# A change to a kernel

A Trainium2 kernel in raw Bass. Each change is traced through the code before it is run; then its result is given, and at the end why.

## The inputs

From the reference program:

~~~python
kernel_name = 'mk_adj_ffn_d4_adj_256_16a8cf'
~~~

The reference program's inputs, by name, type and shape:

~~~text
x: float32 [2708, 256]
adj: float32 [2708, 2708]
L0_gnn_W: float32 [256, 512]
L0_ffn_router_w: float32 [32, 256]
L0_ffn_router_b: float32 [32]
L0_ffn_W1: float32 [32, 256, 64]
L0_ffn_b1: float32 [32, 64]
L0_ffn_W2: float32 [32, 64, 256]
L0_ffn_b2: float32 [32, 256]
L1_gnn_W1: float32 [256, 256]
L1_gnn_b1: float32 [256]
L1_gnn_W2: float32 [256, 256]
L1_gnn_b2: float32 [256]
L1_gnn_W3: float32 [256, 256]
L1_gnn_b3: float32 [256]
L1_gnn_g1: float32 [256]
L1_gnn_be1: float32 [256]
L1_gnn_g2: float32 [256]
L1_gnn_be2: float32 [256]
L1_gnn_g3: float32 [256]
L1_gnn_be3: float32 [256]
L1_ffn_gate_w: float32 [256, 8]
L1_ffn_gate_b: float32 [8]
L1_ffn_W1: float32 [8, 256, 512]
L1_ffn_b1: float32 [8, 512]
L1_ffn_W2: float32 [8, 512, 256]
L1_ffn_b2: float32 [8, 256]
L2_gnn_W_proj: float32 [256, 256]
L2_gnn_b_proj: float32 [256]
L2_gnn_W_gcn: float32 [256, 256]
L2_gnn_b_gcn: float32 [256]
L2_ffn_Wg: float32 [256, 8]
L2_ffn_bg: float32 [8]
L2_ffn_bias: float32 [8]
L2_ffn_W1: float32 [8, 256, 512]
L2_ffn_b1: float32 [8, 512]
L2_ffn_W2: float32 [8, 512, 256]
L2_ffn_b2: float32 [8, 256]
L3_gnn_Wm: float32 [256, 256]
L3_gnn_al: float32 [64]
L3_gnn_ar: float32 [64]
L3_ffn_sW1: float32 [256, 256]
L3_ffn_sb1: float32 [256]
L3_ffn_sW2: float32 [256, 128]
L3_ffn_sb2: float32 [128]
L3_ffn_sW3: float32 [128, 256]
L3_ffn_sb3: float32 [256]
L3_ffn_eW1: float32 [4, 256, 128]
L3_ffn_eb1: float32 [4, 128]
L3_ffn_eW2: float32 [4, 128, 64]
L3_ffn_eb2: float32 [4, 64]
L3_ffn_eW3: float32 [4, 64, 256]
L3_ffn_eb3: float32 [4, 256]
L3_ffn_gW: float32 [256, 4]
L3_ffn_gb: float32 [4]
~~~

## The kernel

This version passes the check below. Parts that the changes do not touch are left out, as marked.

~~~python
from contextlib import ExitStack
import numpy as np
import concourse.bass as bass
from concourse import mybir
F32 = mybir.dt.float32
F16 = mybir.dt.float16
ALU = mybir.AluOpType
ACT = mybir.ActivationFunctionType
AX = mybir.AxisListType
N = 2708
D = 256
P = 128
KT = -(-N // P)
NP = KT * P
FT = D // P
CH = 6
CW = 452
NC = CH * CW
# ... lines 19 to 23 left out
HEADS, HF = 4, 64
THIRD = 2 * CW
# ... lines 26 to 31 left out
E1, H1 = 8, 512
# ... lines 33 to 54 left out
ST = 512
SLOT = KT * P
HS = D + 2
def build(nc, io):
    ctx = ExitStack()
    with ctx:
        def sb(name, shape, dt=F32):
            return ctx.enter_context(nc.sbuf_tensor(name, shape, dt))
        def sem(name):
# ... lines 64 to 66 left out
        XX = sb("XX", [P, KT * D])
        R2 = sb("R2", [P, KT * (HS + D) // 2])
        BIG = sb("BIG", [P, 7 * SLOT + 2048])
        YG = 7 * SLOT
        x = X1[:, :].rearrange("p (t d) -> p t d", t=KT)
        nrow = X2[:, :].rearrange("p (t d) -> p t d", t=KT)
        xT = X2[:, :].rearrange("p (f n) -> p f n", f=FT)
        XH = XX[:, 0:NP].bitcast(F16).rearrange("p (f n) -> p f n", f=FT)
        XL = XX[:, NP:2 * NP].bitcast(F16).rearrange("p (f n) -> p f n", f=FT)
# ... lines 76 to 79 left out
        def pslot(u):
            return BIG[:, u * SLOT:(u + 1) * SLOT].bitcast(F16).rearrange("p (h k c) -> p h k c", h=2, k=KT)
        def aslot(u):
            return BIG[:, u * SLOT:(u + 1) * SLOT].rearrange("p (k c) -> p k c", k=KT)
        wstage = BIG[:, YG:YG + 2048].rearrange("p (u n) -> p u n", u=4)
        yg1 = BIG[:, YG:YG + 1024].rearrange("p (u n) -> p u n", u=4)
        yg2 = BIG[:, YG:YG + 2048].rearrange("p (u a n) -> p u a n", u=4, a=2)
        gbe = BIG[:, YG:YG + 1536].rearrange("p (l w n) -> p l w n", l=3, w=2)
# ... lines 88 to 93 stand in the diff
        many = sb("many", [1, 1], I32)
        many_f = sb("many_f", [P, 4])
        cnt = sb("cnt", [P, KT])
# ... lines 97 to 105 left out
        b2h = sb("b2h", [P, 4, D], F16)
        b2l = sb("b2l", [P, 4, D], F16)
# ... lines 108 to 138 left out
        gm = sb("gm", [P, 2, HEADS])
# ... lines 140 to 144 left out
        xt = sb("xt", [P, 4, 4, P], F16)
        row = sb("row", [P, 3, 2 * D], F16)
        meanf = yln[:, 0, 0:P]
        ps = ctx.enter_context(nc.psum_tensor("ps", [P, 8, 512], F32))
        scratch = nc.dram_tensor("adj_split", (KT, P, 2, KT, P), F16).ap()
# ... lines 150 to 153 left out
        later = nc.dram_tensor("experts_split", (2, 2, P, 4 * E1 * H1), F16).ap()
# ... lines 155 to 166 left out
        def work(at, n, dt=F32):
# ... lines 168 to 172 left out
        hh = work(2560, 512, F16).rearrange("p (u t n) -> p u t n", u=2, t=4)
        hl = work(3072, 512, F16).rearrange("p (u t n) -> p u t n", u=2, t=4)
        yo = work(3584, 1024).rearrange("p (u n) -> p u n", u=4)
# ... lines 176 to 179 left out
        def dyn(start, size):
            return slice(start, start + size) if isinstance(start, int) else bass.DynSlice(start, size)
        sems, counts = {}, {}
        class Stage:
# ... lines 184 to 194 left out
            def at(self, n):
                return self.base[n]
            def end(self, n):
                return self[n], self.base[n] + self.totals[n]
            def wait(self, eng, n, count):
                if count > 0:
                    eng.wait_ge(self[n], self.base[n] + count)
        class Own:
            def __init__(self, name):
                self.sem, self.n = sem(name), 0
            def inc(self, op):
                op.then_inc(self.sem, 1)
                self.n += 1
                return self.n
        dv, ac, po = Own("dve_own"), Own("act_own"), Own("pool_own")
# ... lines 210 to 223 left out
        LC.done = [(LC["ld"], 16 * len(small)), (LC["v"], CONST_DVE)]
# ... lines 225 to 242 left out
        def const_dve(v):
            v.wait_ge(LC["ld"], 16 * len(small))
            v.wait_ge(LC["p"], 3)
            v.tensor_copy(rowh[:, :], rowsf[:, :]).then_inc(LC["v"], 1)
            v.tensor_copy(b2h[:, :, :].rearrange("p a b -> p (a b)"), b2f[:, :]).then_inc(LC["v"], 1)
# ... lines 248 to 253 left out
            v.tensor_tensor(rowl[:, :], rowsf[:, :], rowh[:, :], ALU.subtract).then_inc(LC["v"], 1)
            v.tensor_tensor(b2l[:, :, :].rearrange("p a b -> p (a b)"), b2f[:, :],
                            b2h[:, :, :].rearrange("p a b -> p (a b)"), ALU.subtract).then_inc(LC["v"], 1)
            v.tensor_scalar(padm[:, :], pos1[:, :], float(LAST), None, ALU.is_le).then_inc(LC["v"], 1)
            v.tensor_scalar(padbig[:, :], pos1[:, :], float(LAST), 16384.0, ALU.is_gt, ALU.mult).then_inc(LC["v"], 1)
# ... lines 259 to 269 stand in the diff
                return slice(b * self.width, (b + 1) * self.width)
            def sp(self, sp):
                for b in range(self.n):
                    m = self.base + b
                    if m >= 4:
                        sp.wait_ge(WS["lo"], m - 3)
                    sp.dma_start(wstage[:, m % 4, 0:self.width], self.src[:, self.at(b)]).then_inc(WS[f"ld{m % 4}"], 16)
# ... lines 277 to 283 stand in the diff
                    m = self.base + b
                    pool.wait_ge(WS["hi"], m + 1)
                    pool.tensor_tensor(self.lo[:, self.at(b)], wstage[:, m % 4, 0:self.width], self.hi[:, self.at(b)],
                                       ALU.subtract).then_inc(WS["lo"], 1)
        def fsplit(n):
            return BIG[:, 0:n // 2].bitcast(F16), BIG[:, n // 2:n].bitcast(F16)
        class FromMemory:
            def __init__(self, i, hi, lo, n):
                self.i, self.parts, self.n, self.done = i, (hi, lo), n, []
            def sp(self, sp, sem):
                for c in range(4):
                    at = slice(c * self.n // 4, (c + 1) * self.n // 4)
                    for h in range(2):
                        sp.dma_start(self.parts[h][:, at], later[self.i - 1, h, :, at]).then_inc(sem, 16)
            def act(self, act, first=0, last=None):
                pass
            def pool(self, pool):
                pass
# ... lines 302 to 320 stand in the diff
                    sp.dma_start(later[0, :, :, self.at(b)].rearrange("h p n -> p h n"), self.cut[:, b % 4, :, :])\
# ... lines 322 to 336 stand in the diff
        F = {0: Weights(io["f0"], *fsplit(NF[0]), NF[0] // ST, ST)}
        W[1] = Weights(io["w1"], WH, WLo, 4, WB)
        LATER = LaterWeights()
        for i in (1, 2):
            F[i] = FromMemory(i, *fsplit(NF[i]), NF[i])
            W[i + 1] = Weights(io[f"w{i + 1}"], WH, WLo, 4, WB)
        def stats(v, src, q):
            return dv.inc(v.bn_stats(bst[:, q, :], src))
        def aggregate(v, q):
            return v.bn_aggr(mvt[:, q, :], bst[:, q, :])
        def root_act(act, q, n, s):
            k = ac.inc(act.activation(nrt[:, 5, q:q + n], mvt[:, q:q + n, 1], ACT.Ln, bias=eps[:, 0:1]))
            act.wait_ge(ac.sem, k)
            act.activation(nrt[:, 0, q:q + n], nrt[:, 5, q:q + n], ACT.Exp, scale=-0.5).then_inc(s["le"], 1)
        def root_pool(pool, q, n, s):
            k = po.inc(pool.tensor_scalar(nrt[:, 5, q:q + n], mvt[:, q:q + n, 1], LN_EPS, None, ALU.add))
            pool.wait_ge(po.sem, k)
            pool.tensor_tensor(nrt[:, 0, q:q + n], nrt[:, 5, q:q + n], mhalf[:, 0:n], ALU.pow).then_inc(s["le"], 1)
        def newton(v, q, n, last=True):
            r = nrt[:, 0, q:q + n]
            k = dv.inc(v.scalar_tensor_tensor(nrt[:, 1, q:q + n], mvt[:, q:q + n, 1], LN_EPS, r, ALU.add, ALU.mult))
            v.wait_ge(dv.sem, k)
            k = dv.inc(v.scalar_tensor_tensor(nrt[:, 2, q:q + n], nrt[:, 1, q:q + n], -0.5, r, ALU.mult, ALU.mult))
            v.wait_ge(dv.sem, k)
            op = v.scalar_tensor_tensor(nrt[:, 3, q:q + n], nrt[:, 2, q:q + n], 1.5, r, ALU.add, ALU.mult)
            if not last:
                return op
            v.wait_ge(dv.sem, dv.inc(op))
            return v.scalar_tensor_tensor(nrt[:, 4, q:q + n], mvt[:, q:q + n, 0], -1.0, nrt[:, 3, q:q + n],
                                          ALU.mult, ALU.mult)
# ... lines 367 to 405 left out
        class S0:
            def __init__(self):
                self.st = Stage("seq", tx=PR, xe=PR, ag=PR, le=PR, rs=PR, y=PR, t=PR, xh=PR, xl=PR, mm=PR, xa=PR,
                                hh=PR, hl=PR)
# ... lines 410 to 482 left out
                        v.tensor_tensor(x[:, pair(j), :], x[:, pair(j), :], ps[:, b:b + 2, 0:D], ALU.add).then_inc(s["xa"], 1)
# ... lines 484 to 601 left out
        class C1:
            GR = -(-PR // 2)
# ... lines 604 to 724 left out
        class C2:
            SPREAD = [(c, h) for c in range(2) for h in range(HEADS)]
# ... lines 727 to 803 left out
                        act.activation(self.columns(xT, j), self.tile(j % 2), ACT.Copy).then_inc(s["xe"], 1)
                        s.wait(act, "t", j + 1)
                        act.activation(self.columns(XH, j), self.tile(2 + j % 2), ACT.Copy).then_inc(s["xh"], 1)
# ... lines 807 to 836 left out
        class Rows:
# ... lines 838 to 840 left out
            def totals():
                return dict(rs=KT, y=KT, rh=KT, rl=KT, xv=KT, lg=KT, **{f"sr{u}": 16 * len(range(u, KT, 3)) for u in range(3)})
# ... lines 843 to 861 left out
            def high(self, act, s, t, turned):
                s.wait(act, "rs", t + 1)
                act.activation(yln[:, t % 4, :], x[:, t, :], ACT.Identity, bias=nrt[:, 4, t % 4:t % 4 + 1],
                               scale=nrt[:, 3, t % 4:t % 4 + 1]).then_inc(s["y"], 1)
                if t >= 3:
                    s.wait(act, f"sr{t % 3}", 16 * (t // 3))
                    s.wait(act, "t", turned + t - 2)
                s.wait(act, "y", t + 1)
                act.activation(row[:, t % 3, 0:D], yln[:, t % 4, :], ACT.Copy).then_inc(s["rh"], 1)
            def low(self, v, s, t):
                s.wait(v, "rh", t + 1)
                v.tensor_tensor(row[:, t % 3, D:2 * D], yln[:, t % 4, :], row[:, t % 3, 0:D], ALU.subtract).then_inc(s["rl"], 1)
            def away(self, act, s, t, turned):
                s.wait(act, "t", turned + t + 1)
                s.wait(act, "lg", t - 3)
                act.activation(xt[:, t % 4, :, :].rearrange("p q c -> p (q c)"), ps[:, 2 + t % 2, 0:D].bitcast(F16), ACT.Copy)\
                   .then_inc(s["xv"], 1)
                act.dma_start(xrows[t * P:(t + 1) * P, :], row[:, t % 3, :]).then_inc(s[f"sr{t % 3}"], 16)
        def statistics(v, s, t, q):
            k = stats(v, x[:, t, :], q)
            v.wait_ge(dv.sem, k)
            aggregate(v, q).then_inc(s["ag"], 1)
# ... lines 884 to 887 left out
        class P0:
            def __init__(self, flow):
                self.rows = Rows(E0, 4 * D, ["router_b"])
                self.st = Stage("seq", **{f"d{4 + u}": 16 * len(range(u, KT, 3)) for u in range(3)},
                                **{f"w{u}": 16 * len(range(u, KT, 4)) for u in range(4)},
                                hi=KT, lo=KT, used=KT, ev=KT, ag=KT, le=KT, t=KT, zp=1, **Rows.totals())
# ... lines 894 to 898 left out
            def load(self, sp, t):
                s = self.st
                dst = aslot(4 + t % 3)
                cols = min(P, NC - t * P)
                src = io["adjT"].rearrange("(k p) i -> p k i", p=P)[:, :, t * P:t * P + cols]
                sp.dma_start(dst[:, :, 0:cols], src).then_inc(s[f"d{4 + t % 3}"], 16)
# ... lines 905 to 911 left out
            def pe(self, pe):
                s, rows = self.st, self.rows
# ... lines 914 to 930 left out
            def act(self, act):
                s, rows = self.st, self.rows
# ... lines 933 to 951 left out
            def dve(self, v):
                s, rows = self.st, self.rows
                def split(t):
                    s.wait(v, "hi", t + 1)
                    v.tensor_tensor(pslot(t % 4)[:, 1], aslot(4 + t % 3), pslot(t % 4)[:, 0], ALU.subtract).then_inc(s["lo"], 1)
# ... lines 957 to 970 left out
                for t in range(KT + 1):
# ... lines 972 to 974 left out
                    if t >= 1:
                        s.wait(v, "le", t)
                        newton(v, (t - 1) % 4, 1).then_inc(s["rs"], 1)
                    if t + 2 < KT:
                        split(t + 2)
                    if t >= 1:
                        rows.low(v, s, t - 1)
        class P1:
            def __init__(self, flow, free, kept):
                self.rows = Rows(E1, 6 * D, ["gate_b"])
# ... lines 985 to 1008 stand in the diff
            def pe(self, pe):
                s, rows, T3 = self.st, self.rows, 3 * KT
                def vectors():
                    s.wait(pe, "dg", 14)
                    for i in range(3):
# ... lines 1014 to 1016 left out
                        mm.then_inc(s["gm"], 1)
                    for q in range(2):
                        mm = pe.matmul(ps[:, 4, q * P:(q + 1) * P], onesf[:, :], diag[:, 12 + q, :], start=True, stop=True)
                    mm.then_inc(s["gm"], 1)
                def turn(m):
                    s.wait(pe, "ny", m + 1)
                    s.wait(pe, "xl", m - 1)
# ... lines 1024 to 1036 left out
                for n in range(T3):
# ... lines 1038 to 1042 left out
                    for k in range(KT):
                        if n == 0 and k % 2 == 0:
                            self.flow.st.wait(pe, "hl", k // 2 + 1)
                        if n == 0 and k == 21:
                            vectors()
                        m = n - 1
                        if 0 <= m < 2 * KT and k == 14:
                            turn(m)
                        if 0 <= m < 2 * KT and k == 19:
# ... lines 1052 to 1065 stand in the diff
                s, rows = self.st, self.rows
                def raw(m):
                    s.wait(act, "used", m + 1)
                    s.wait(act, "ev", m - 1)
                    act.activation(etmp[:, m % 2, :], ps[:, m % 2, 0:D], ACT.Relu, scale=dinv[:, m % KT:m % KT + 1])\
                       .then_inc(s["e1"], 1)
                def right(m):
                    t, h = m % KT, self.H[m // KT + 1][0]
                    s.wait(act, "mm", m + 1)
                    act.activation(h[:, t, 0:D], ps[:, 4 + m % 2, 0:D], ACT.Identity, scale=dinv[:, t:t + 1]).then_inc(s["hh"], 1)
                def turned(m):
                    s.wait(act, "t", m + 1)
                    s.wait(act, "mm", m - 3)
                    act.activation(xt[:, m % 4, 0:2, :], ps[:, 2 + m % 2, 0:D].rearrange("p (f c) -> p f c", f=FT), ACT.Copy)\
                       .then_inc(s["xh"], 1)
                for i in range(3):
                    s.wait(act, "gm", i + 1)
# ... lines 1083 to 1111 stand in the diff
                s, rows = self.st, self.rows
                names = [("g1", "be1"), ("g2", "be2"), ("g3", "be3")]
                q = 0
                for c in [n for two in names for n in two] + ["b_gcn"]:
                    for f in range(FT):
                        a = _COLS[c] + f
                        v.tensor_scalar(diag[:, q, :], ident[:, :], cols[:, a:a + 1], None, ALU.mult).then_inc(s["dg"], 1)
                        q += 1
                s.wait(v, "gb", 4)
                dv.inc(v.tensor_tensor(bgl[:, :], ps[0:1, 4, 0:D], bgh[:, :], ALU.subtract))
                def add(m):
                    t = m % KT
                    s.wait(v, "e1", m + 1)
                    v.tensor_tensor(nrow[:, t, :], nrow[:, t, :], etmp[:, m % 2, :], ALU.add).then_inc(s["ev"], 1)
                    s.wait(v, "ev", m + 1)
                def right(m):
                    t, (h, l) = m % KT, self.H[m // KT + 1]
                    s.wait(v, "hh", m + 1)
                    v.scalar_tensor_tensor(l[:, t, :], ps[:, 4 + m % 2, 0:D], dinv[:, t:t + 1], h[:, t, 0:D], ALU.mult, ALU.subtract)\
                     .then_inc(s["hl"], 1)
                def norm(m, q):
                    t, i = m % KT, m // KT
                    k = dv.inc(v.scalar_tensor_tensor(yln[:, t % 4, :], nrow[:, t, :], mvt[:, q, 0:1], gbe[:, i, 0, :],
                                                      ALU.subtract, ALU.mult))
                    v.wait_ge(dv.sem, k)
                    return v.scalar_tensor_tensor(nrow[:, t, :], yln[:, t % 4, :], nrt[:, 3, q:q + 1], gbe[:, i, 1, :],
                                                  ALU.mult, ALU.add)
                def count(c):
# ... lines 1140 to 1175 stand in the diff
                self.st = Stage("seq", **{f"d{4 + u}": 16 * len(range(u, KT, 3)) for u in range(3)}, r=KT, th=KT, zp=1,
                                hi=KT, lo=KT, used=KT, ev=KT, ag=KT, le=KT, t=KT, **Rows.totals())
                self.flow, self.free, self.top = flow, free, top
                self.done = [self.st.end(n) for n in ("sr0", "sr1", "sr2", "lg")]
                self.freed = [self.st.end("used")]
# ... lines 1181 to 1193 left out
            def pe(self, pe):
                s, rows = self.st, self.rows
# ... lines 1196 to 1221 left out
            def act(self, act):
                s, rows = self.st, self.rows
# ... lines 1224 to 1240 left out
            def dve(self, v):
                s, rows = self.st, self.rows
# ... lines 1243 to 1250 left out
                    v.tensor_tensor(pslot(t % 4)[:, 1], aslot(4 + t % 3), pslot(t % 4)[:, 0], ALU.subtract).then_inc(s["lo"], 1)
# ... lines 1252 to 1272 left out
        class Route:
# ... lines 1274 to 1285 left out
            def sp(self, sp):
                for s, v in self.prod.freed:
                    sp.wait_ge(s, v)
                if self.i:
# ... lines 1290 to 1296 stand in the diff
                F[self.i].pool(pool)
            def pe(self, pe):
                s, E = self.st, self.E
# ... lines 1300 to 1306 left out
                J = self.J
# ... lines 1308 to 1334 left out
            def dve(self, v):
                s, E, A, J = self.st, self.E, self.A, self.J
# ... lines 1337 to 1420 left out
                high, low = (hl16[:, i, 0:A * KT] for i in range(2))
# ... lines 1422 to 1455 left out
        class Degrees:
# ... lines 1457 to 1462 left out
            def dve(self, v):
# ... lines 1464 to 1467 left out
                v.wait_ge(dv.sem, dv.inc(v.tensor_tensor(dtmp[:, 0, :], degs[:, :], dinv[:, :], ALU.mult)))
                k = dv.inc(v.scalar_tensor_tensor(dtmp[:, 1, :], dtmp[:, 0, :], -0.5, dinv[:, :], ALU.mult, ALU.mult))
                v.wait_ge(dv.sem, k)
                v.scalar_tensor_tensor(dinv[:, :], dtmp[:, 1, :], 1.5, dinv[:, :], ALU.add, ALU.mult).then_inc(s["ok"], 1)
        class Many:
# ... lines 1473 to 1483 left out
                v.tensor_reduce(many_f[:, 0:1], cnt[:, :], AX.X, ALU.max).then_inc(s["mx"], 1)
            def answer(self, v):
                s = self.st
# ... lines 1487 to 1492 stand in the diff
                self.scattered = E != E0
                J = self.J
                self.st = Stage("seq", **{f"g{u}": 16 * len(range(u, J, 4)) for u in range(4)}, t3=J, xf=J, hm=J, ha=J, hi=J, lo=J,
                                ym=J, yo=J, **{self.out(u): 16 * len(range(u, J, 4)) for u in range(4)},
                                **(dict(rh=LATER.N, rl=LATER.N, **{f"{n}{u}": 4 * LATER.N for n in "dw" for u in range(4)})
                                   if i == 1 else {}))
                self.hid, self.b1, self.b2, self.func, self.route = hid, b1, i, func, route
                self.done = [self.st.end(self.out(u)) for u in range(4)]
# ... lines 1501 to 1505 left out
            def experts(self, eng, j):
                E = self.E
                v = eng.value_load(eid[0:1, j:j + 1], min_val=0, max_val=E ** 3 - 1)
                return v % E, (v // E) % E, v // E ** 2
# ... lines 1510 to 1540 left out
            def pool(self, pool, deg=None):
# ... lines 1542 to 1558 left out
                for j in range(self.J):
                    if j + 7 < self.J:
                        gather(j + 7)
                    if self.scattered:
                        s.wait(pool, "yo", j + 1)
                        pool.indirect_dma_start(ys_dram[:, :], bass.IndirectOffsetOnAxis(ap=idxs[:, j:j + 1], axis=0),
                                                yo[:, j % 4, :], None).then_inc(s[self.out(j % 4)], 16)
            def pe(self, pe):
                after(pe, self.route, F[self.i])
                s, E, HT = self.st, self.E, self.HT
# ... lines 1569 to 1580 left out
                                          xg[:, j % 4, i * P:(i + 1) * P], ident16[:, :])
                    mm.then_inc(s["t3"], 1)
                def hidden(j):
# ... lines 1584 to 1590 stand in the diff
                    for t in range(HT):
                        out = ps[:, 2 + u, t * P:(t + 1) * P]
                        for f in range(FT):
                            w = dyn(at[j] + t * P, P)
# ... lines 1595 to 1597 left out
                def result(j):
                    u = j % 2
                    s.wait(pe, "lo", j + 1)
                    s.wait(pe, "yo", j - 1)
# ... lines 1602 to 1611 stand in the diff
                turn(2)
                hidden(1)
                for j in range(J):
# ... lines 1615 to 1619 left out
            def act(self, act):
                after(act, self.route)
                s, E, HT, J, e = self.st, self.E, self.HT, self.J, {}
                def turned(j):
                    u = j % 2
                    s.wait(act, "t3", j + 1)
                    s.wait(act, "hm", j - 1)
                    act.activation(xf[:, u, :, :].rearrange("p i n -> p (i n)"), ps[:, u, 0:D].bitcast(F16), ACT.Copy)\
                       .then_inc(s["xf"], 1)
                def hidden(j):
# ... lines 1630 to 1640 left out
                    s.wait(act, "ym", j - 1)
                    act.activation(hh[:, u, 0:HT, :], hact[:, u, 0:HT, :], ACT.Copy).then_inc(s["hi"], 1)
# ... lines 1643 to 1645 left out
                turned(2)
                hidden(1)
                for j in range(J):
                    if j + 3 < J:
                        turned(j + 3)
                    if j + 2 < J:
                        hidden(j + 2)
# ... lines 1653 to 1659 stand in the diff
                    v.tensor_tensor(hl[:, u, 0:HT, :], hact[:, u, 0:HT, :], hh[:, u, 0:HT, :], ALU.subtract).then_inc(s["lo"], 1)
                def result(j):
# ... lines 1662 to 1667 stand in the diff
                    low(j)
                for j in range(J):
                    if j + 2 < J:
                        low(j + 2)
# ... lines 1672 to 1674 left out
                    if self.i == 1 and 0 <= j - 2 < LATER.N:
                        self.weights_low(v, j - 2)
        class TopRows:
# ... lines 1678 to 1682 left out
            A, F, S, E, O = (BIG[:, i * NP:(i + 1) * NP] for i in range(5))
# ... lines 1684 to 1714 left out
            def dve(self, v):
                s = self.st
                A, F, S, E, O = self.A, self.F, self.S, self.E, self.O
                cand, bit, trial, ge = (bits[:, i, :] for i in range(4))
                left, n = room[:, 0, :], room[:, 1, :]
                with self.branch(v), v.Fori(0, KT) as t:
                    at = t * (self.BITS * self.STEP + self.REST)
                    done = 0
# ... lines 1723 to 1852 left out
                    v.tensor_tensor(cwl[0:E, cs], ps[0:E, 2 + g % 2, 0:n], cwh[0:E, cs], ALU.subtract).then_inc(s["lo"], 1)
# ... lines 1854 to 1889 left out
                v.sem_inc(s["lo"], 2)
# ... lines 1891 to 1909 left out
                def low(c, u):
                    v.wait_ge(s["hi"], s.at("hi") + c + 1)
                    y = ln_d[:, u, :, :] if self.gamma is None else self.src[:, :, chunk(c)]
                    v.tensor_tensor(XL[:, :, chunk(c)], y, XH[:, :, chunk(c)], ALU.subtract).then_inc(s["lo"], 1)
# ... lines 1914 to 1939 left out
                def high(c, u):
                    act.wait_ge(s["y"], s.at("y") + c + 1)
                    y = ln_d[:, u, :, :]
                    if self.gamma is not None:
                        g0, b0 = self.gamma
                        y = self.src[:, :, chunk(c)]
                        for f in range(FT):
                            op = act.activation(self.src[:, f, chunk(c)], ln_d[:, u, f, :], ACT.Identity,
                                                scale=cols[:, g0 + f:g0 + f + 1], bias=cols[:, b0 + f:b0 + f + 1])
                        op.then_inc(s["g"], 1)
                        act.wait_ge(s["g"], s.at("g") + c + 1)
                    act.activation(XH[:, :, chunk(c)], y, ACT.Copy).then_inc(s["hi"], 1)
# ... lines 1952 to 1962 left out
        class GAT:
# ... lines 1964 to 2099 left out
                def turned():
                    for g in range(6):
                        n = min(4 * P, NP - 4 * P * g)
                        act.wait_ge(s["tr"], g + 1)
                        act.activation(self.QT[0:HEADS, 4 * P * g:4 * P * g + n], ps[0:HEADS, 6 + g % 2, 0:n], ACT.Copy)\
                           .then_inc(s["qt"], 1)
# ... lines 2106 to 2155 left out
            def dve(self, v):
# ... lines 2157 to 2163 left out
                both = ps[:, 6, 0:8 * KT].rearrange("p (t i h) -> p i t h", i=2, h=HEADS)
# ... lines 2165 to 2227 left out
        class FFN3:
# ... lines 2229 to 2233 left out
            hi = BIG[:, W3N + 9 * CW:W3N + 9 * CW + 9 * CW // 2].bitcast(F16).rearrange("p (t n) -> p t n", t=9)
# ... lines 2235 to 2243 left out
            def pe(self, pe):
# ... lines 2245 to 2247 left out
                with pe.Fori(0, CH) as c:
                    X = [(XH[:, f, chunk(c)], XL[:, f, chunk(c)]) for f in range(FT)]
                    H = [(self.hi[:, t, :], self.lo[:, t, :]) for t in range(9)]
# ... lines 2251 to 2301 left out
            def dve(self, v):
                after(v, *self.before)
                s = self.st
                with v.Fori(0, CH) as c:
                    for i in range(9):
# ... lines 2307 to 2312 left out
                        v.wait_ge(s["hi"], c * 9 + i + 1)
                        v.tensor_tensor(self.lo[:, i, :], src, self.hi[:, i, :], ALU.subtract).then_inc(s["lo"], 1)
# ... lines 2315 to 2317 left out
                        op = v.tensor_tensor(x, x, ps[:, 6 + f, 0:CW], ALU.add)
                    op.then_inc(s["ev"], 1)
        class LastWeights(Weights):
# ... lines 2321 to 2327 stand in the diff
                                       ALU.subtract).then_inc(WS["lo"], 1)
        s0 = S0()
        p0 = P0(s0)
# ... lines 2331 to 2351 left out
        def _(sp):
# ... lines 2353 to 2375 left out
        def _(act):
# ... lines 2377 to 2396 left out
        def _(v):
# ... lines 2398 to 2419 left out
        def _(pool):
# ... lines 2421 to 2438 left out
        def _(pe):
# ... lines 2440 to 2464 left out
def layout(i):
# ... lines 2466 to 2481 left out
    for n, E, H in ((0, E0, H0), (1, E1, H1), (2, E1, H1)):
        w1 = i[f"L{n}_ffn_W1"].transpose(1, 0, 2).reshape(D, E * H)
        w2 = i[f"L{n}_ffn_W2"].reshape(E * H, D)
# ... lines 2485 to 2499 left out
        at = slice(e % 2 * H0, (e % 2 + 1) * H0)
# ... lines 2501 to 2505 left out
    b2 = np.zeros((P, 4, D), f32)
# ... lines 2507 to 2527 left out
    io = {k[3:]: nc.dram_tensor(k, v.shape, mybir.dt.from_np(v.dtype), kind="ExternalInput").ap()
          for k, v in arrays.items()}
# ... lines 2530 to 2534 left out
~~~

## The check

Each version is built for the chip and then run in the instruction-level simulator with its race detector on. The run must end, and the outputs must be finite and agree with the reference within bounds. A version can fail by a data race, a semaphore race, a deadlock, NaN or inf, wrong values, a read of memory that it has not written, or a refusal by the build. The simulator fills memory that was never written with NaN and refuses most reads of bytes that still belong to an earlier tile. The race detector takes semaphore waits and drains, with what follows from them, as order. Queue order serves between TensorE's matmuls and transposes, except in the row-tile case below; on another engine it does not order a compute instruction's write after an earlier compute instruction's read, whatever the distance. It also counts as data races, when nothing orders them, two engines on one PSUM bank and 32-partition quadrant, reads included; two matmuls from different row tiles of one tiling mode into one bank and quadrant; and two Pool instructions in which different Q7 cores both read or both write the same 16 partitions, the cores being counted from each operand's start partition. A wait on an engine's compute instruction covers its earlier compute instructions. Most reads of SBUF or PSUM bytes last written under another tensor's name are refused, padding included.

## Change 1, to the kernel above

~~~diff
--- before.py
+++ after.py
@@ -88,6 +88,7 @@
         etmp = BIG[:, YG + 1536:YG + 2048].rearrange("p (u n) -> p u n", u=2)
         gv = BIG[:, YG + 512:YG + 512 + 5 * KT * HEADS].rearrange("p (i n) -> p i n", i=5)
         selE = BIG[:, 16384:16384 + E0 * P // 2].bitcast(F16)
+        b2rows = BIG[:, 16384:16384 + E1 * D]
         rowsf = XX[0:1, 0:NROWS]
         b2f = XX[:, NROWS:NROWS + 4 * D]
         itmp = XX[:, NROWS + 4 * D:NROWS + 4 * D + 512].bitcast(I32)
@@ -259,11 +260,11 @@
             v.memset(cnt[:, :], 0.0).then_inc(LC["v"], 1)
             v.memset(dtmp[:, :, :], 0.0).then_inc(LC["v"], 1)
         WS = Stage("w", ld0=0, ld1=0, ld2=0, ld3=0, hi=0, lo=0)
-        wblocks = [0]
+        wblocks, others = [0], [0]
         class Weights:
             def __init__(self, src, hi, lo, n, width):
                 self.src, self.hi, self.lo, self.n, self.width = src, hi, lo, n, width
-                self.base = wblocks[0]
+                self.base, self.other = wblocks[0], others[0] // 4
                 wblocks[0] += n
                 self.done = [(WS["lo"], wblocks[0])]
             def at(self, b):
@@ -277,7 +278,7 @@
             def act(self, act, first=0, last=None):
                 for b in range(first, self.n if last is None else last):
                     m = self.base + b
-                    act.wait_ge(WS[f"ld{m % 4}"], 16 * (m // 4) + 16)
+                    act.wait_ge(WS[f"ld{m % 4}"], 16 * (m // 4 - self.other) + 16)
                     act.activation(self.hi[:, self.at(b)], wstage[:, m % 4, 0:self.width], ACT.Copy).then_inc(WS["hi"], 1)
             def pool(self, pool):
                 for b in range(self.n):
@@ -302,19 +303,24 @@
         class LaterWeights:
             N = 4 * E1 * H1 // ST
             GROUPS = N // 2
-            raw = XX[:, 0:4 * ST].rearrange("p (u n) -> p u n", u=4)
-            cut = XX[:, 4 * ST:8 * ST].bitcast(F16).rearrange("p (u h n) -> p u h n", u=4, h=2)
+            LD = ("th", "nn", "fm", "tx", "xe", "xa")
+            raw = XX[:, 0:6 * ST].rearrange("p (u n) -> p u n", u=6)
+            cut = XX[:, 6 * ST:10 * ST].bitcast(F16).rearrange("p (u h n) -> p u h n", u=4, h=2)
             def __init__(self):
                 self.base = wblocks[0]
                 wblocks[0] += self.N
+                others[0] += self.N
             @staticmethod
             def at(b):
                 return slice(b * ST, (b + 1) * ST)
-            def load(self, sp, g):
+            def totals(self):
+                return dict(**{n: 16 * len(range(u, self.N, 6)) for u, n in enumerate(self.LD)},
+                            **{f"w{u}": 4 * self.N for u in range(4)})
+            def load(self, sp, s, g):
                 for b in (2 * g, 2 * g + 1):
-                    m = self.base + b
-                    sp.wait_ge(WS["lo"], m - 3)
-                    sp.dma_start(self.raw[:, b % 4, :], io["f1"][:, self.at(b)]).then_inc(WS[f"ld{m % 4}"], 16)
+                    if b >= 6:
+                        sp.wait_ge(WS["lo"], self.base + b - 5)
+                    sp.dma_start(self.raw[:, b % 6, :], io["f1"][:, self.at(b)]).then_inc(s[self.LD[b % 6]], 16)
             def store(self, sp, s, g):
                 for b in (2 * g, 2 * g + 1):
                     sp.wait_ge(WS["lo"], self.base + b + 1)
@@ -322,15 +328,14 @@
                       .then_inc(s[f"w{b % 4}"], 16)
             def high(self, act, s, g):
                 for b in (2 * g, 2 * g + 1):
-                    m = self.base + b
-                    act.wait_ge(WS[f"ld{m % 4}"], 16 * (m // 4) + 16)
+                    s.wait(act, self.LD[b % 6], 16 * (b // 6) + 16)
                     s.wait(act, f"w{b % 4}", 16 * (b // 4))
-                    act.activation(self.cut[:, b % 4, 0, :], self.raw[:, b % 4, :], ACT.Copy).then_inc(WS["hi"], 1)
+                    act.activation(self.cut[:, b % 4, 0, :], self.raw[:, b % 6, :], ACT.Copy).then_inc(WS["hi"], 1)
             def low(self, pool):
                 for b in range(self.N):
                     m = self.base + b
                     pool.wait_ge(WS["hi"], m + 1)
-                    pool.tensor_tensor(self.cut[:, b % 4, 1, :], self.raw[:, b % 4, :], self.cut[:, b % 4, 0, :], ALU.subtract)\
+                    pool.tensor_tensor(self.cut[:, b % 4, 1, :], self.raw[:, b % 6, :], self.cut[:, b % 4, 0, :], ALU.subtract)\
                         .then_inc(WS["lo"], 1)
         NF = {0: 4 * E0 * H0, 1: 4 * E1 * H1, 2: 4 * E1 * H1}
         W = {0: Weights(io["w0"], WH, WLo, 4, WB)}
@@ -985,24 +990,25 @@
                 T3 = 3 * KT
                 self.st = Stage("seq", **{f"d{u}": 16 * T3 // 6 for u in range(6)}, d6=16 * KT, cb=KT,
                                 used=T3, e1=T3, ev=T3, ag=T3 + KT, le=T3 + KT, ny=2 * KT, xh=2 * KT, xl=2 * KT, mm=2 * KT,
-                                hh=2 * KT, hl=2 * KT, t=T3, **{f"w{u}": 4 * LATER.N for u in range(4)}, dg=14, gm=4, gb=4, **Rows.totals())
+                                hh=2 * KT, hl=2 * KT, t=T3, **LATER.totals(), dg=14, gm=4, gb=4, **Rows.totals())
                 self.flow, self.free, self.kept = flow, free, kept
                 self.H = [(HAh, HAl), (HBh, HBl), (HAh, HAl)]
                 self.done = [self.st.end(n) for n in ("sr0", "sr1", "sr2", "lg", "w0", "w1", "w2", "w3")]
-                self.freed = [self.st.end("used"), self.st.end("rl"), self.st.end("cb")]
+                self.freed = [self.st.end(n) for n in ("used", "rl", "cb", "w0", "w1", "w2", "w3")]
                 self.counted = [self.st.end("cb")]
             def sp(self, sp):
                 s = self.st
                 after(sp, self.free, self.kept)
-                for n in range(3 * KT):
+                for n in range(3 * KT + 2):
                     s.wait(sp, "used", n - 5)
-                    sp.dma_start(pslot(n % 6), scratch[n % KT]).then_inc(s[f"d{n % 6}"], 16)
                     g = n - 2 * KT - 5
-                    if 0 <= g - 1 < LATER.GROUPS:
-                        LATER.store(sp, s, g - 1)
+                    if 0 <= g - 3 < LATER.GROUPS:
+                        LATER.store(sp, s, g - 3)
+                    if n < 3 * KT:
+                        sp.dma_start(pslot(n % 6), scratch[n % KT]).then_inc(s[f"d{n % 6}"], 16)
                     if 0 <= g < LATER.GROUPS:
-                        LATER.load(sp, g)
-                    if n % 3 == 2:
+                        LATER.load(sp, s, g)
+                    if n % 3 == 2 and n < 3 * KT:
                         c = n // 3
                         s.wait(sp, "cb", c)
                         sp.dma_start(BIG[:, 6 * SLOT:7 * SLOT], io["adj"][c * P:(c + 1) * P, :]).then_inc(s["d6"], 16)
@@ -1052,14 +1058,14 @@
                             linear(m)
                         if p and t == 0 and k >= 19:
                             s.wait(pe, "hl", (p - 1) * KT + k + 1)
-                        m = n - 2 - 2 * KT
-                        if m >= 0 and k == 4:
+                        m = n - 3 - 2 * KT
+                        if m >= 0 and k == 6:
                             rows.turn(pe, s, m, 2 * KT)
-                        if m >= 0 and k == 13:
+                        if m >= 0 and k == 14:
                             rows.logits(pe, s, m)
                         mm = three(pe, out, pr, k, h, l, D, k == 0, k == KT - 1)
                     mm.then_inc(s["used"], 1)
-                for t in (KT - 2, KT - 1):
+                for t in range(KT - 3, KT):
                     rows.turn(pe, s, t, 2 * KT)
                     rows.logits(pe, s, t)
             def act(self, act):
@@ -1083,29 +1089,31 @@
                     act.activation(gbe[:, i, :, :].rearrange("p w n -> p (w n)"), ps[:, 5 + i, :], ACT.Copy).then_inc(s["gb"], 1)
                 s.wait(act, "gm", 4)
                 act.activation(bgh[:, :], ps[0:1, 4, 0:D], ACT.Copy).then_inc(s["gb"], 1)
-                for n in range(1, 3 * KT + 2):
+                for n in range(1, 2 * KT + 1):
                     m = n - 1
-                    if m < 3 * KT:
-                        raw(m)
-                    if m < 2 * KT:
-                        if m % KT:
-                            right(m - 1)
-                        s.wait(act, "ag", m + 1)
-                        root_act(act, m % 4, 1, s)
-                        turned(m)
-                        if m % KT == KT - 1:
-                            right(m)
-                        continue
-                    t = m - 2 * KT
-                    if t >= 1:
-                        rows.away(act, s, t - 1, 2 * KT)
+                    raw(m)
+                    if m % KT:
+                        right(m - 1)
+                    s.wait(act, "ag", m + 1)
+                    root_act(act, m % 4, 1, s)
+                    turned(m)
+                    if m % KT == KT - 1:
+                        right(m)
+                for t in range(KT + 2):
                     if t < KT:
-                        for i in range(2):
-                            s.wait(act, "ag", 2 * KT + 2 * t + i + 1)
-                            root_act(act, t % 4 + (4 if i == 0 else 0), 1, s)
-                        rows.high(act, s, t, 2 * KT)
-                    if 0 <= t - 1 < LATER.GROUPS:
-                        LATER.high(act, s, t - 1)
+                        raw(2 * KT + t)
+                    if 1 <= t <= KT:
+                        s.wait(act, "ag", 2 * KT + 2 * t)
+                        root_act(act, (t - 1) % 4, 1, s)
+                    if t < KT:
+                        s.wait(act, "ag", 2 * KT + 2 * t + 1)
+                        root_act(act, 4 + t % 4, 1, s)
+                    if 1 <= t <= KT:
+                        rows.high(act, s, t - 1, 2 * KT)
+                    if t >= 2:
+                        rows.away(act, s, t - 2, 2 * KT)
+                    if 0 <= t - 2 < LATER.GROUPS:
+                        LATER.high(act, s, t - 2)
             def pool(self, pool):
                 LATER.low(pool)
             def dve(self, v):
@@ -1140,36 +1148,45 @@
                     v.wait_ge(s["d6"], s.at("d6") + 16 * c + 16)
                     rows32 = BIG[:, 6 * SLOT:7 * SLOT]
                     v.tensor_scalar(rows32, rows32, 0.0, None, ALU.is_gt, ALU.add, accum_out=cnt[:, c:c + 1]).then_inc(s["cb"], 1)
-                for m in range(3 * KT):
+                for m in range(2 * KT):
                     t = m % KT
                     add(m)
-                    q = m % 4 if m < 2 * KT else 4 + t % 4
+                    q = m % 4
                     k = stats(v, nrow[:, t, :], q)
                     v.wait_ge(dv.sem, k)
                     aggregate(v, q).then_inc(s["ag"], 1)
-                    if m < 2 * KT and t:
+                    if t:
                         right(m - 1)
-                    s.wait(v, "le", m + 1 if m < 2 * KT else 2 * KT + 2 * t + 1)
+                    s.wait(v, "le", m + 1)
                     v.wait_ge(dv.sem, dv.inc(newton(v, q, 1, last=False)))
-                    op = norm(m, q)
-                    if m < 2 * KT:
-                        op.then_inc(s["ny"], 1)
-                        if m % 3 == 1:
-                            count(m // 3)
-                        s.wait(v, "xh", m + 1)
-                        v.tensor_tensor(xt[:, m % 4, 2:4, :], ps[:, 2 + m % 2, 0:D].rearrange("p (f c) -> p f c", f=FT),
-                                        xt[:, m % 4, 0:2, :], ALU.subtract).then_inc(s["xl"], 1)
-                        if t == KT - 1:
-                            right(m)
-                        continue
-                    v.wait_ge(dv.sem, dv.inc(op))
-                    v.wait_ge(dv.sem, dv.inc(v.tensor_tensor(x[:, t, :], x[:, t, :], nrow[:, t, :], ALU.add)))
-                    statistics(v, s, t, t % 4)
+                    norm(m, q).then_inc(s["ny"], 1)
                     if m % 3 == 1:
                         count(m // 3)
-                    s.wait(v, "le", 2 * KT + 2 * t + 2)
-                    newton(v, t % 4, 1).then_inc(s["rs"], 1)
-                    rows.low(v, s, t)
+                    s.wait(v, "xh", m + 1)
+                    v.tensor_tensor(xt[:, m % 4, 2:4, :], ps[:, 2 + m % 2, 0:D].rearrange("p (f c) -> p f c", f=FT),
+                                    xt[:, m % 4, 0:2, :], ALU.subtract).then_inc(s["xl"], 1)
+                    if t == KT - 1:
+                        right(m)
+                for t in range(KT + 1):
+                    m, q = 2 * KT + t, 4 + t % 4
+                    if t < KT:
+                        add(m)
+                        k = stats(v, nrow[:, t, :], q)
+                        v.wait_ge(dv.sem, k)
+                        aggregate(v, q).then_inc(s["ag"], 1)
+                    if t:
+                        s.wait(v, "le", 2 * KT + 2 * t)
+                        newton(v, (t - 1) % 4, 1).then_inc(s["rs"], 1)
+                    if t < KT:
+                        s.wait(v, "le", 2 * KT + 2 * t + 1)
+                        v.wait_ge(dv.sem, dv.inc(newton(v, q, 1, last=False)))
+                        v.wait_ge(dv.sem, dv.inc(norm(m, q)))
+                        v.wait_ge(dv.sem, dv.inc(v.tensor_tensor(x[:, t, :], x[:, t, :], nrow[:, t, :], ALU.add)))
+                        statistics(v, s, t, t % 4)
+                    if t:
+                        rows.low(v, s, t - 1)
+                    if t < KT and m % 3 == 1:
+                        count(m // 3)
         class P2:
             def __init__(self, flow, free, top):
                 self.rows = Rows(E1, 4 * D, ["bg", "bias"])
@@ -1290,7 +1307,11 @@
                     F[self.i].sp(sp, self.st["sel"])
                 else:
                     F[0].sp(sp)
-                sp.dma_start(selE, io["selE"]).then_inc(self.st["sel"], 16)
+                if self.A == 1:
+                    sp.dma_start(selE, io["selE"]).then_inc(self.st["sel"], 16)
+                else:
+                    b2 = io["b2"][0:self.E, self.i * D:(self.i + 1) * D].rearrange("(o e) d -> o e d", o=1)
+                    sp.dma_start(b2rows.rearrange("p (e d) -> p e d", d=D), b2.to_broadcast([P, self.E, D])).then_inc(self.st["sel"], 16)
                 after(sp, self.prod)
                 W[self.i + 1].sp(sp)
             def pool(self, pool):
@@ -1487,6 +1508,10 @@
                 s.wait(v, "ar", 1)
                 v.wait_ge(dv.sem, dv.inc(v.tensor_scalar(many_f[:, 2:3], many_f[:, 1:2], float(TOPK_ROWS), None, ALU.is_gt)))
                 v.tensor_copy(many[:, :], many_f[0:1, 2:3]).then_inc(s["ok"], 1)
+        def with_bias(v, s, e, out, both, done):
+            k = dv.inc(v.tensor_tensor(out, both[:, 0:D], b2rows[:, dyn(e * D, D)], ALU.add))
+            v.wait_ge(dv.sem, k)
+            v.tensor_tensor(out, out, both[:, D:2 * D], ALU.add).then_inc(s[done], 1)
         class Experts:
             def __init__(self, i, E, hid, b1, func, route):
                 self.i, self.J, self.E, self.HT = i, TILES[E], E, max(1, hid // E // P)
@@ -1584,7 +1609,8 @@
                     u = j % 2
                     if j % 2 == 0:
                         for i, z in enumerate(self.experts(pe, j)[0:2]):
-                            e[j + i] = pe.snap(z * P)
+                            if not self.scattered:
+                                e[j + i] = pe.snap(z * P)
                             at[j + i] = pe.snap(first(z) * P)
                     s.wait(pe, "xf", j + 1)
                     s.wait(pe, "ha", j - 1)
@@ -1602,10 +1628,13 @@
                     for t in range(HT):
                         w = W2[:, :, dyn(at[j] * 2 + t * D, D)]
                         pe.matmul(ps[:, 4 + u, :].rearrange("p (h d) -> p h d", h=2), hh[:, u, t, :], w, start=t == 0, stop=False)
-                        pe.matmul(ps[:, 4 + u, 0:D], hl[:, u, t, :], w[:, 0], start=False, stop=False)
-                    sel = selE[:, dyn(e[j], P)]
-                    pe.matmul(ps[:, 4 + u, 0:D], sel, b2h[:, self.b2, :], start=False, stop=False)
-                    pe.matmul(ps[:, 4 + u, 0:D], sel, b2l[:, self.b2, :], start=False, stop=True).then_inc(s["ym"], 1)
+                        mm = pe.matmul(ps[:, 4 + u, 0:D], hl[:, u, t, :], w[:, 0], start=False,
+                                       stop=self.scattered and t == HT - 1)
+                    if not self.scattered:
+                        sel = selE[:, dyn(e[j], P)]
+                        pe.matmul(ps[:, 4 + u, 0:D], sel, b2h[:, self.b2, :], start=False, stop=False)
+                        mm = pe.matmul(ps[:, 4 + u, 0:D], sel, b2l[:, self.b2, :], start=False, stop=True)
+                    mm.then_inc(s["ym"], 1)
                 turn(0)
                 turn(1)
                 hidden(0)
@@ -1653,7 +1682,7 @@
                     if self.i == 1 and 0 <= j - 2 < LATER.N:
                         self.weights_high(act, j - 2)
             def dve(self, v, between=None):
-                s, HT, J = self.st, self.HT, self.J
+                s, HT, J, e = self.st, self.HT, self.J, {}
                 def low(j):
                     u = j % 2
                     s.wait(v, "hi", j + 1)
@@ -1662,6 +1691,11 @@
                     s.wait(v, "ym", j + 1)
                     if j >= 4:
                         s.wait(v, self.out(j % 4), 16 * (j // 4))
+                    if self.scattered:
+                        if j % 2 == 0:
+                            e[j], e[j + 1], _ = self.experts(v, j)
+                        with_bias(v, s, e[j], yo[:, j % 4, :], ps[:, 4 + j % 2, :], "yo")
+                        return
                     v.tensor_reduce(yo[:, j % 4, :], ps[:, 4 + j % 2, :].rearrange("p (h d) -> p d h", h=2), AX.X, ALU.add)\
                      .then_inc(s["yo"], 1)
                 for j in range(2):
@@ -2321,7 +2355,7 @@
             def pool(self, pool):
                 for b in range(self.n):
                     m = self.base + b
-                    pool.wait_ge(WS[f"ld{m % 4}"], 16 * (m // 4) + 16)
+                    pool.wait_ge(WS[f"ld{m % 4}"], 16 * (m // 4 - self.other) + 16)
                     pool.tensor_copy(self.hi[:, self.at(b)], wstage[:, m % 4, 0:self.width]).then_inc(WS["hi"], 1)
                     pool.wait_ge(WS["hi"], m + 1)
                     pool.tensor_tensor(self.lo[:, self.at(b)], wstage[:, m % 4, 0:self.width], self.hi[:, self.at(b)],
~~~

### Trace

1. Hunks, in diff order.
 - `b2rows`: new fp32 name on BIG[16384:18432].
 - `Weights`: `ld` waits drop by `self.other`; `others` counts the LATER blocks.
 - `LaterWeights`: raw goes from 4 to 6 slots, cut moves to XX[3072:5120], loads count on `th nn fm tx xe xa`.
 - `P1`: stage totals, `freed`, SP loop of 68 trips with stores three groups behind, PE row turns one tile later, Act and DVE third pass re-pipelined.
 - `Route.sp`: loads `selE` or broadcast b2 rows.
 - `with_bias`, `Experts`: bias leaves PE and is added on DVE; `stop` moves.
 - `LastWeights`: same `ld` correction.

2. Weight counts. LATER has N = 4·8·512/512 = 32 blocks, 16 groups. Any 32 consecutive m hold 8 of each residue. W[2] and W[3] are built after LATER, so `other` = 8 and `m // 4 - 8` equals the real earlier loads on that `ld`. W[0], F[0] and W[1] have other = 0. Exact.

3. XX space. raw ends at 3072 and cut at 5120; XX has 22·256 = 5632 columns. Might something live there in P1? The placement of HB is left out. The first load is at n = 49 after `s.wait(sp, "used", 44)`, when both earlier passes are finished on PE, and pass three reads HA. Even if HB fills XX, it is dead by then. The removed `lo` wait for b < 6 guarded reuse of raw slots, which have no earlier LATER block.

4. LATER semaphores. The totals are 6,6,5,5,5,5 loads times 16. Load b=6 waits `base + 1`, which is block 0's lo; b=31 waits `base + 26`, block 25. High of b=6 waits for 32 on `th`, both loads complete; load b=6 is issued only after block 0's lo, which follows Act's wait for 16. Two loads on one semaphore are therefore never in flight together. Names do not collide with the other printed P1 keys or `Rows.totals`. Other stages count these names by ones, but `s.wait` adds the stage base. The skill page "DMA: Bandwidth & Descriptors" asks for a dedicated semaphore, zero at first DMA use and waited in multiples of 16; whether the builder enforces this on a reused one is not printed. The hidden stage ordering decides the rest.

5. SP progress. Group g is loaded at n = 49+g and stored at n = 52+g. Act does `LATER.high(g)` at t = g+2. It needs `raw(46+g)`, used 47+g, and SP at 52+g has issued slots through 51+g. High also needs the store of group g-2, issued at n = 50+g. For g=0, no store is needed; for g=8, store 6 at n=58 needs only high(6). The last store, group 15, is at n = 67, where the wait is used 62. Slot DMAs stop at n = 65. No cycle.

6. Act against DVE in pass three. At t=0: raw(44), ag 45, le 45; DVE does norm, then the second statistics give ag 46. At t=1 Act waits ag 46, root slot 0, le 46; then ag 47, root slot 5, le 47. DVE at t=1 gives ag 47 before waiting le 46, then le 47. At t=22 both use 88 = T3+KT. `statistics(..., t % 4)` and `newton(v, (t - 1) % 4, ...)` agree with `high(t-1)`.

7. PE against Act. Row m turns at n = m+47, k=6. `low(m)` runs at DVE t=m+1, needing used m+46, already given by n = m+45. Logits at k=14 need `away(m)` at Act t=m+2, whose `raw(46+m)` needs used m+47, given by n = m+46. Its `high(m+1)` needs statistics of m+1, with the same reach. The loop handles rows 0..18 and the tail 19..21. In the tail `away(20)` follows turn(20), and logits(19) needs only away(19).

8. Count. `count(c)` at m = 3c+1 waits for the adj load at n = 3c+2. SP reaches it after used 3c-3 and store 3c-50, which needs Act at t = 3c-48, five tiles behind DVE. SP's `cb` c needs count(c-1) at m = 3c-2. Closes.

9. Shared rows. Does yln or row get overwritten too soon? norm(t) writes yln[t%4] after DVE's low(t-4), which waited `rh`. Act's high(t) waits `rs`, a DVE instruction after low(t-4). row[t%3] waits `sr` and `t`, and away(t-3) ran two Act trips before high(t). xt slots 0..3 are rewritten after PE's row turn at n ≥ 47, behind linear(43). All ordered.

10. b2rows fill. F[1] hi/lo end at 16384, so b2rows abuts them. Slots 5 and 6 (14080..19712) overlap it: `used` frees 5 and `cb` frees 6. P2's `used` follows the splits of slots 4..6. FromMemory now reads `later` after full w counts (4·32 = 128 = 8 stores of 16). Whether A is 1 exactly for E0 is left out; the tile count depends on E alone, which fits. The layout of io["b2"] is hidden; `b2f` with 4·D columns suggests a flat row.

11. DVE reads. Where is the wait on `sel`? result(j) waits `ym`, and PE's sel-covered start (`after(pe, self.route, F[self.i])`) precedes that; F[1].done is empty, so the route entry must cover the F data and this DMA on `sel`. The eid `value_load` follows the same wait. Index order matches PE's `[0:2]`; the largest start is 7·256, ending at 2048.

12. Arithmetic. Each add has one PSUM input, as "PSUM — Partial Sum Buffer" requires of VectorE. The first result is waited on through `dv`. `yo` fires at the second add, so PE's reuse of bank 4+u is guarded. The last matmul of t = HT-1 stops and carries `ym`; the upper half was written by the preceding matmul. The fp32 bias replaces the hi+lo pair.

13. Reuse of b2rows. The next phase's `free` is built in left-out lines. `Experts.done` is the scatter completion, which follows every `yo` and so every bias read. A free on `ym` alone would leave the last read open, but nothing printed says so.

14. Forecast: a pass. The riskiest new access is DVE's read of `b2rows`; `s.wait(v, "ym", j + 1)` closes its fill, and the scatter counts in `done` close its reuse. What remains are hidden arguments.

Verdict before the run: it passes the check (chance of passing: 72 in 100).

### Result

The version passed the check. It also gave the right result on a Trainium2 chip.

## Why change 1 passed

A near version failed with a data race:

~~~text
RaceCondition: Single-core race (core 0)
READ(experts_split) without proper synchronization with prior op WRITE(experts_split) that updates seq_w0 to 432, but this READ only waited on seq_w0 >= 416. Both are SDMA packets (numbered per (queue, engine) ring, over the whole run, in the order their producers registered them): prior is packets on HWDGE queue of SP (qSPDynamicHW) engines 0,1,2,3,4,5,6,7,8,9,10,11,12,13,14,15 (#284 on engine 0); current is packets on HWDGE queue of SP (qSPDynamicHW) engines 0,1,2,3,4,5,6,7,8,9,10,11,12,13,14,15 (#294 on engine 0): same ring (engine 0), but no packet from #284 up to (not including) #294 carr [cut]
[cut]
~~~

From that version to this one:

~~~diff
--- before.py
+++ after.py
@@ -261,9 +261,9 @@
             v.memset(dtmp[:, :, :], 0.0).then_inc(LC["v"], 1)
         WS = Stage("w", ld0=0, ld1=0, ld2=0, ld3=0, hi=0, lo=0)
-        wblocks = [0]
+        wblocks, others = [0], [0]
         class Weights:
             def __init__(self, src, hi, lo, n, width):
                 self.src, self.hi, self.lo, self.n, self.width = src, hi, lo, n, width
-                self.base = wblocks[0]
+                self.base, self.other = wblocks[0], others[0] // 4
                 wblocks[0] += n
                 self.done = [(WS["lo"], wblocks[0])]
@@ -279,5 +279,5 @@
                 for b in range(first, self.n if last is None else last):
                     m = self.base + b
-                    act.wait_ge(WS[f"ld{m % 4}"], 16 * (m // 4) + 16)
+                    act.wait_ge(WS[f"ld{m % 4}"], 16 * (m // 4 - self.other) + 16)
                     act.activation(self.hi[:, self.at(b)], wstage[:, m % 4, 0:self.width], ACT.Copy).then_inc(WS["hi"], 1)
             def pool(self, pool):
@@ -310,4 +310,5 @@
                 self.base = wblocks[0]
                 wblocks[0] += self.N
+                others[0] += self.N
             @staticmethod
             def at(b):
@@ -994,5 +995,5 @@
                 self.H = [(HAh, HAl), (HBh, HBl), (HAh, HAl)]
                 self.done = [self.st.end(n) for n in ("sr0", "sr1", "sr2", "lg", "w0", "w1", "w2", "w3")]
-                self.freed = [self.st.end("used"), self.st.end("rl"), self.st.end("cb")]
+                self.freed = [self.st.end(n) for n in ("used", "rl", "cb", "w0", "w1", "w2", "w3")]
                 self.counted = [self.st.end("cb")]
             def sp(self, sp):
@@ -2355,5 +2356,5 @@
                 for b in range(self.n):
                     m = self.base + b
-                    pool.wait_ge(WS[f"ld{m % 4}"], 16 * (m // 4) + 16)
+                    pool.wait_ge(WS[f"ld{m % 4}"], 16 * (m // 4 - self.other) + 16)
                     pool.tensor_copy(self.hi[:, self.at(b)], wstage[:, m % 4, 0:self.width]).then_inc(WS["hi"], 1)
                     pool.wait_ge(WS["hi"], m + 1)
~~~

The easiest place to break was the read of `later` by `FromMemory.sp`. SP now stores group g at n = 52+g, so groups 14 and 15 go out at n = 66 and 67, after the last adjacency load at n = 65. The line `self.freed = [self.st.end(n) for n in ("used", "rl", "cb", "w0", "w1", "w2", "w3")]` makes SP wait for all eight stores per semaphore.

The near version freed only `used`, `rl` and `cb`. Act's last `w0` wait, at b = 28, is 16·7 = 112; the store of block 28 brings 128. The message's 416 and 432 fit a base of 304, so the exposed write is likely block 28.

The earlier kernel's `freed` was as short. There group 15 was stored at n = 65, before the adjacency load of the same trip, and `cb` follows that load. Its strongly ordered increment likely covered the stores: the DMA skill page gives that rule, and the cut message speaks of packets on the same ring. The page also says queue order alone does not order a read after a write.

The near version also kept `16 * (m // 4) + 16` for weights built after the 32 blocks, 128 above what their loads reach. That would hang later; not run.

The trace in hindsight. The forecast was right. Step 10 decided it, with `later` read "after full w counts (4·32 = 128 = 8 stores of 16)"; step 2 closed the `ld` counts. Step 10 did not say that the old order, adjacency load after the last store, had made those waits needless before. The pass settles for the simulator the doubts on left-out lines: the placement of HB and reused semaphores (steps 3 and 4), the condition on A and the layout of `io["b2"]` (step 10), the route's cover of `sel` (step 11), and reuse of `b2rows` (step 13). The chip gave the right result too.

To carry over. When DRAM stores move behind the last DMA whose completion is waited for, check that the reader of that DRAM waits for the full count of every store semaphore. When loads leave a shared semaphore, recount each later wait on it.
